# A change to a kernel

A Trainium2 kernel in raw Bass. Each change is traced through the code before it is run; then its result is given, and at the end why.

## The kernel

This version passes the check below. Parts that the changes do not touch are left out, as marked.

~~~python
from contextlib import ExitStack
import concourse.bass as bass
from concourse import mybir
ALU = mybir.AluOpType
ACT = mybir.ActivationFunctionType
AX = mybir.AxisListType
F32 = mybir.dt.float32
F16 = mybir.dt.float16
I32 = mybir.dt.int32
U32 = mybir.dt.uint32
P = 128
EPS = 1e-5
REL = 8
WA, WA_LOG2 = 16, 4
WR, WR_LOG2 = 64, 6
REGS = 32
POOL_SHARE = (2, 5)
FIELDS = 8
AHEAD = 4
FX = 1024.0
ROWS_FIRST = 8
EARLY = 3
class Mark:
    def __init__(self, sem):
        self.sem, self.n = sem, 0
    def up(self, by=1):
        self.n += by
        return self.n
def turn_table(nb, solo):
    pieces, freed, at = [], [("act", 0)] * 6, {"act": 0, "dve": 0}
    for i in range(nb):
        for j0, n in [(i, 1)] + [(j, min(8, nb - j)) for j in range(i + 1, nb, 8)]:
            k = len(pieces)
            pa, pb = 2 * k % 6, (2 * k + 1) % 6
            p = dict(i=i, j0=j0, n=n, pa=pa, pb=pb, free_a=freed[pa], free_b=freed[pb])
            p["a"] = "dve" if k + 1 > solo and (j0 == i or (k + 1) % 3 == 0) else "act"
            at[p["a"]] += 1
            freed[pa] = (p["a"], at[p["a"]])
# ... lines 39 to 46 left out
def gnn_stack(nc, io, out):
    N, D = io["x"].shape
    E = io["src"].shape[0]
    NB = -(-N // P)
    NP = NB * P
    FULL = N // P
    TAILN = N - FULL * P
    T = -(-E // P)
    TB = -(-T // P)
    TFULL = (E // P) // P
    TROWS = E // P - TFULL * P
    TREST = E - (E // P) * P
    TLAST = T - TFULL * P
    NWA = -(-N // WA)
    JA = T + NWA - 1
    JR = T + -(-N // WR) - 1
    H = io["L3_gnn_W1"].shape[2]
    HB = H // P
    CH = 512
    NCH = -(-NP // CH)
    chunk = [(c * CH, min(CH, NP - c * CH)) for c in range(NCH)]
    quads = [range(b, min(b + 4, NB)) for b in range(0, NB, 4)]
    NQ = len(quads)
    G = WR * REL // P
    GN = P // REL
    NW4 = NB * P // WR
    WPB = P // WR
    RR = REL + 1
    GB = WPB * G
    ctx = ExitStack()
    with ctx:
        def sem(name):
            return ctx.enter_context(nc.semaphore(name))
        def sb(name, shape, dt, where=None):
            return (where or ctx).enter_context(nc.sbuf_tensor(name, shape, dt))
        banks = ctx.enter_context(nc.psum_tensor("banks", [P, 8, CH], F32))
        bank = [banks[:, i, :] for i in range(8)]
        pair = [banks[:, 2 * i:2 * i + 2, :].rearrange("p a b -> p (a b)") for i in range(4)]
        ident = sb("ident", [P, P], F32)
# ... lines 86 to 100 left out
        scr_w = nc.dram_tensor("scr_windows", [1, JR], I32, kind="Internal").ap()
        scr_i = nc.dram_tensor("scr_index", [P, 2, JR], I32, kind="Internal").ap()
        scr_c = nc.dram_tensor("scr_code", [P, JR], F32, kind="Internal").ap()
        table1 = nc.dram_tensor("table1", [NP, 2 * D], F16, kind="Internal").ap()
        table2 = nc.dram_tensor("table2", [NP * REL, 2 * D], F16, kind="Internal").ap()
        ROW_NAMES = ["L0_gnn_b1", "L0_gnn_g1", "L0_gnn_beta1", "L0_gnn_b2", "L0_gnn_g2", "L0_gnn_beta2",
                     "L0_gnn_b3", "L0_gnn_g3", "L0_gnn_beta3", "L1_gnn_b", "L3_gnn_b2"]
        ROW = {name: rows[:, k, :] for k, name in enumerate(ROW_NAMES)}
        COL_NAMES = ["L2_gnn_b1", "L2_gnn_g1", "L2_gnn_beta1", "L2_gnn_b2", "L2_gnn_g2", "L2_gnn_beta2"]
        COL = {name: colp[:, k:k + 1] for k, name in enumerate(COL_NAMES)}
# ... lines 111 to 114 left out
        def carve(shape, dt=F32):
            n = 1
            for k in shape[1:]:
                n *= k
            v = flat[0:shape[0], carved[0]:carved[0] + n]
            carved[0] += n
            shape = list(shape)
            if dt == F16:
                shape[-1] *= 2
            if dt != F32:
                v = v.bitcast(dt)
            if len(shape) == 3:
                v = v.rearrange("p (a b) -> p a b", b=shape[2])
            if len(shape) == 4:
                v = v.rearrange("p (a b c) -> p a b c", b=shape[2], c=shape[3])
            assert carved[0] <= NB * NP // 2
            return v
        nlo = zT[:, 0:JA]
        code = zT[:, JA:2 * JA]
        NWORD = -(-JA // FIELDS)
        NGATE = -(-JA // 4)
# ... lines 136 to 148 left out
        S_LO, S_HI, TYPE, D_LO, D_HI, TILE = 0, 1, 2, (3, 5), (4, 6), 7
        piece = carve([P, 8, TB, P // 2], F16)
        NPICK = 5
# ... lines 152 to 162 left out
        LG = 4
        NLO, NHI, NWIN = 8, 8, 8
        AHEAD_LO, AHEAD_HI = 5, 6
        NC = NB * WA
        NG_LO = -(-JA // LG)
        own = ExitStack()
        iota = sb("iota", [P, NC], F16, own)
        minus_iota = sb("minus_iota", [P, P], F16, own)
        lo_hot = sb("lo_hot", [P, NLO, LG, P], F16, own)
        hi_hot = sb("hi_hot", [P, NHI, NC], F16, own)
        own.close()
        dense = ExitStack()
        split = sb("split", [P, NB, 2, D], F16, dense)
        hT = split[:, :, :, :].rearrange("p b s d -> p (b s d)").bitcast(F32)
        weights = sb("weights", [P, 7, D], F32, dense)
        deg = sb("deg", [P, NB], F32, dense)
        dinv = sb("dinv", [P, NB], F32, dense)
        W_NAMES = ["L0_gnn_W1", "L0_gnn_W2", "L0_gnn_W3", "L1_gnn_W", "L2_gnn_W1", "L2_gnn_W2"]
        WT = {name: weights[:, k, :] for k, name in enumerate(W_NAMES)}
        dense.close()
        rel = ExitStack()
        carved[0] = 0
        NG = 6
        NPAIR = 3
        sums = carve([P, NW4, G, D + 1])
        gath = carve([P, NG, D + 1], F16)
        hot = carve([P, NG, G * P // 2], F16)
        iota_r = carve([P, G * P // 2], F16)
        index = carve([P, 2, JR], I32)
        code_r = carve([P, JR])
        win = carve([1, JR], I32)
        place = carve([P, REL, P])
        inv = carve([P, NW4 * G])
        w1 = carve([P, RR * H])
        w2 = carve([P, HB * RR * D])
        w1_r = w1.rearrange("p (r o) -> p r o", o=H)
        w2_r = w2.rearrange("p (h r d) -> p h r d", r=RR, d=D)
        ones_all = carve([P, P])
        parts = carve([P, 2, REL * 2, D // 2], F16)
        w1p = sb("w1p", [P, 2, RR, H], F16, rel)
        w2p = w1.bitcast(F16).rearrange("p (q h r d) -> p q h r d", q=2, h=HB, r=RR)
        rowT = w2.bitcast(F16).rearrange("p (s q r n) -> p s q r n", s=2, q=2, r=RR)
        hTp = sb("hTp", [P, 2, 2, HB, P], F16, rel)
        h32 = sb("h32", [P, HB, P], F32, rel)
        bound = sb("bound", [P, 16], F32, rel)
        boundi = sb("boundi", [P, 4], I32, rel)
        scales = sb("scales", [P, 2, 4], F32, rel)
        unscale = sb("unscale", [P, 8], F32, rel)
        rel.close()
        adj_ctx.close()
        sums_g = sums[:, :, :, :].rearrange("p w g d -> p (w g) d")
        sq1, sqr = zT[:, 0:RR * H], zT[:, RR * H:RR * H + HB * D]
        sq2 = w1p.rearrange("p q r o -> p (q r o)").bitcast(F32)[:, 0:HB * REL * D]
        sqb = h32[:, 0, 0:HB]
        root_out = znode
        PRODUCTS = ((1, 0), (0, 1), (0, 0))
        W2C = REL * D
        assert W2C == 2 * CH
        x_in, param_in, prev_in, plan_out, weight_in = (
            sem(n) for n in ("x_in", "param_in", "prev_in", "plan_out", "weight_in"))
# ... lines 223 to 226 left out
        PARAMS = 16 * (len(ROW_NAMES) + len(COL_NAMES) + HB + 1)
        const_set, cleared, own_dve, own_act, own_pool = (
            sem(n) for n in ("const_set", "cleared", "own_dve", "own_act", "own_pool"))
# ... lines 230 to 242 left out
        pre_split, split_hi, split_lo, summed, z_act, projected, proj_read, normed, norm_act, norm_dve = (
            sem(n) for n in ("pre_split", "split_hi", "split_lo", "summed", "z_act", "projected", "proj_read",
                             "normed", "norm_act", "norm_dve"))
        w_turned, w_set, eps_set = (sem(n) for n in ("w_turned", "w_set", "eps_set"))
        mlp_sum, mlp_out, mlp_scale, mlp_relu, mlp_turned, x_added = (
            sem(n) for n in ("mlp_sum", "mlp_out", "mlp_scale", "mlp_relu", "mlp_turned", "x_added"))
        rel_set, place_set, ones_set, sums_zero = (sem(n) for n in ("rel_set", "place_set", "ones_set", "sums_zero"))
        hot_set, scattered, accumulated = (sem(n) for n in ("hot_set", "scattered", "accumulated"))
        squared, square_sum, bound_set, bound_root, scale_set, w_high, w_low = (
            sem(n) for n in ("squared", "square_sum", "bound_set", "bound_root", "scale_set", "w_high", "w_low"))
        row_scaled, row_turned, row_high, row_low, x_turned, x_high, x_low = (
            sem(n) for n in ("row_scaled", "row_turned", "row_high", "row_low", "x_turned", "x_high", "x_low"))
        hid_sum, hid_relu, hid_high, hid_low, tab_sum, root_sum, tab_high, tab_low, root_read, root_ready = (
            sem(n) for n in ("hid_sum", "hid_relu", "hid_high", "hid_low", "tab_sum", "root_sum", "tab_high", "tab_low",
                             "root_read", "root_ready"))
        placed, place_read = sem("placed"), sem("place_read")
        PICKS = [(0, a0, min(CH, JA - a0)) for a0 in range(0, JA, CH)]
        NADJ = len(PICKS)
        PICKS += [(1, a0, min(CH, JR - a0)) for a0 in range(0, JR, CH)]
        NREL = len(PICKS) - NADJ
        SUMS_OF = ({0: [S_LO], 1: [S_HI], 2: [D_LO[0], D_HI[0]], 3: [TILE]},
                   {0: [S_LO, S_HI], 1: [TYPE], 2: [D_LO[1], D_HI[1]], 3: [TILE]})
        def by_pool(g):
            return g * POOL_SHARE[0] % POOL_SHARE[1] < POOL_SHARE[0]
        def steps_of(g):
            return range(g * LG, min((g + 1) * LG, JA))
        pool_groups = [g for g in range(NG_LO) if by_pool(g)]
        low_at, made = {}, {True: 0, False: 0}
        for g in range(NG_LO):
            made[by_pool(g)] += len(steps_of(g))
            low_at[g] = made[by_pool(g)]
        TURNS = [turn_table(NB, 0), turn_table(NB, 18)]
        AGG = {"L0_1": 0, "L0_2": 1, "L0_3": 2, "L1": 3, "L2": 4}
        def flip(v, n):
            return v[:, 0:n * P].rearrange("p (n q) -> p n q", q=P)
        def bcast(row, n):
            return row.unsqueeze(1).broadcast_to([P, n, D])
        def percol(col):
            return col.unsqueeze(2).broadcast_to([P, col.shape[1], D])
        SQUARES = []
        SQUARES.append(("W1", bank[6], [sq1[:, c:c + H] for c in range(0, RR * H, H)]))
# ... lines 284 to 288 left out
        NB_ODD, NB_EVEN = NB // 2, NB - NB // 2
        LATE = 4 * EARLY
        LATE_ODD = NB_ODD - LATE // 2
        NORM_ACT_LAST = 2 * LATE_ODD + NB_ODD + LATE_ODD + NB_ODD
        NORM_DVE_LAST = 2 * (NB - LATE_ODD) + NB + NB_EVEN + (NB - LATE_ODD) + NB_EVEN
# ... lines 294 to 296 left out
        def _(e):
# ... lines 298 to 326 left out
            for k, name in enumerate(W_NAMES):
                e.dma_start(weights[:, k, :], io[name]).then_inc(weight_in, 16)
            e.wait_ge(summed, NCH * 5)
            e.wait_ge(plan_out, 48 * NREL)
            e.dma_start(index[:, :, :], scr_i).then_inc(list_in, 16)
            e.dma_start(code_r[:, :], scr_c).then_inc(list_in, 16)
            e.dma_start(win[:, :], scr_w).then_inc(list_in, 16)
            e.dma_start(w1_r[:, 0:REL, :], io["L3_gnn_W1"].rearrange("r k o -> k r o")).then_inc(l3_in, 16)
            e.dma_start(w1_r[:, REL, :], io["L3_gnn_root1"]).then_inc(l3_in, 16)
            for h in range(HB):
                e.dma_start(w2_r[:, h, 0:REL, :],
                            io["L3_gnn_W2"][:, h * P:h * P + P, :].rearrange("r k o -> k r o")).then_inc(l3_in, 16)
            e.dma_start(w2_r[:, :, REL, :], io["L3_gnn_root2"].rearrange("(h k) o -> k h o", k=P)).then_inc(l3_in, 16)
            for i, quad in enumerate(quads):
                q0, q1 = quad[0], quad[-1] + 1
# ... lines 342 to 344 left out
            for nb in range(NB):
                s = nb % 2
                e.wait_ge(tab_low, 2 * nb + 2)
                e.dma_start(table2[nb * P * REL:(nb + 1) * P * REL, :].rearrange("(p r) f -> p (r f)", r=REL),
                            parts[:, s, :, :].rearrange("p r d -> p (r d)")).then_inc(table2_out[s], 16)
            n_dve, n_act = 0, 0
            for i, quad in enumerate(quads):
# ... lines 352 to 366 left out
        def _(e):
# ... lines 368 to 390 left out
            for j in range(JA):
# ... lines 392 to 397 left out
                if j % LG == 0:
                    e.wait_ge(low_pool if by_pool(g) else low_dve, low_at[g])
                if j % 2 == 0:
                    e.wait_ge(high, min(j + 2, JA))
# ... lines 402 to 405 left out
            def turn(t):
                pieces, freed = TURNS[t], {"act": back_act[t], "dve": back_dve[t]}
                def count(b):
                    last = [p for p in pieces if p["i"] == b][-1]["row_done"]
                    e.wait_ge(back_act[t], last["act"])
                    if last["dve"]:
                        e.wait_ge(back_dve[t], last["dve"])
                    for h in range(NB):
                        m = e.matmul(bank[7][:, b:b + 1], adj[:, h, b * P:b * P + P], ones16[:, :],
                                     start=(h == 0), stop=(h == NB - 1))
                    if b == NB - 1:
                        m.then_inc(counted[t], 1)
                for p in pieces:
                    i, j0, n = p["i"], p["j0"], p["n"]
                    if j0 == i and i:
                        counts_due = i - 1
                    for who, value in (p["free_a"], p["free_b"]):
                        if value:
                            e.wait_ge(freed[who], value)
                    va, vb = bank[p["pa"]].bitcast(F16), bank[p["pb"]].bitcast(F16)
                    for m in range(n):
                        j = j0 + m
                        w = e.transpose(va[:, m * P:m * P + P], adj[:, i, j * P:j * P + P], ident16[:, :])
                    if j0 != i:
                        for m in range(n):
                            j = j0 + m
                            w = e.transpose(vb[:, m * P:m * P + P], adj[:, j, i * P:i * P + P], ident16[:, :])
                    w.then_inc(turned[t], 1)
                    if j0 + n == NB and i:
                        count(i - 1)
                count(NB - 1)
# ... lines 437 to 461 left out
            def project(a, i):
                W = WT[f"L0_gnn_W{a + 1}"] if a < 3 else weights[:, 6, :]
                if a == 3 and i == 0:
                    e.wait_ge(w_set, 1)
                e.wait_ge(z_act, NCH * a + i + 1)
                for b in quads[i]:
                    m = e.matmul(bank[i][:, b % 4 * P:b % 4 * P + P], zT[:, b * P:b * P + P], W, start=True, stop=True)
                m.then_inc(projected, 1)
            def first_mlp(a, c):
                c0, n = chunk[c]
                e.wait_ge(z_act, NCH * a + c + 1)
                e.matmul(bank[c][:, 0:n], WT["L2_gnn_W1"], zT[:, c0:c0 + n], start=True, stop=True).then_inc(mlp_sum, 1)
# ... lines 474 to 486 left out
            e.wait_ge(degree_read[1], 1)
            e.transpose(bank[7][:, 0:P], WT["L1_gnn_W"], ident[:, :]).then_inc(w_turned, 1)
            aggregate(3, project)
            e.wait_ge(eps_set, 1)
# ... lines 491 to 496 left out
            e.wait_ge(mlp_relu, 4)
            for b in range(NB):
                m = e.transpose(bank[b // 4 % 7][:, b % 4 * P:b % 4 * P + P], cur[:, b * P:b * P + P], ident[:, :])
                if b % 4 == 3 or b == NB - 1:
                    m.then_inc(mlp_turned, 1)
            def scatter(which):
                base = which * JR
                for j in range(JR):
                    s = j % NG
                    uses = which * (-(-(JR - s) // NG)) + j // NG + 1
                    e.wait_ge(gathered[s], 16 * uses)
                    e.wait_ge(hot_set, base + j + 1)
                    if j >= NPAIR:
                        e.wait_ge(accumulated, base + j - NPAIR + 1)
                    ps = pair[j % NPAIR]
                    for g in range(G):
                        for q, (a, b) in enumerate([(D, 2 * D + 1), (0, D)]):
                            m = e.matmul(ps[:, g * CH // 2:g * CH // 2 + b - a], hot[:, s, g * P:g * P + P],
                                         gath[:, s, a:b], start=(q == 0), stop=(q == 1), skip_group_check=True)
                    m.then_inc(scattered, 1)
                    if which == 0 and j >= REGS:
                        between(j - REGS)
            starts = [0, RR, 14, 16, 24]
            bits = {starts[i] + p: (i, p) for i, (_, _, pieces) in enumerate(SQUARES) for p in range(len(pieces))}
            def between(t):
                if t in bits:
                    i, p = bits[t]
                    _, to, pieces = SQUARES[i]
                    if t == 0:
                        e.wait_ge(squared, 4)
                        e.wait_ge(ones_set, 1)
                    if p == 0 and i >= 2:
                        e.wait_ge(bound_set, {2: 2, 3: 1, 4: 3}[i])
                    v = pieces[p]
                    e.matmul(to[:, 0:v.shape[1]], ones_all[:, :], v, start=(p == 0), stop=(p == len(pieces) - 1),
                             skip_group_check=True).then_inc(square_sum, 1)
            def turn_rows(nb):
                g0 = nb * GB
                for h in range(2):
                    e.wait_ge(row_scaled, nb + 1)
                    if nb:
                        e.wait_ge(row_low, 2 * (nb - 1) + h + 1)
                    for q in range(4):
                        m = e.transpose(bank[h][:, q * P:q * P + P], sums_g[:, g0 + 4 * h + q, 0:D], ident[:, :])
                    m.then_inc(row_turned, 1)
                if nb:
                    e.wait_ge(x_low, nb)
                e.transpose(bank[2][:, 0:P], xres[:, nb, :], ident[:, :]).then_inc(x_turned, 1)
            def hidden(nb):
                s = nb % 2
                e.wait_ge(row_low, 2 * nb + 2)
                e.wait_ge(x_low, nb + 1)
                if nb:
                    e.wait_ge(hid_relu, HB * nb)
                for o in range(HB):
                    for i, (wq, zq) in enumerate(PRODUCTS):
                        for r in range(RR):
                            m = e.matmul(bank[3][:, o * P:o * P + P], w1p[:, wq, r, o * P:o * P + P], rowT[:, s, zq, r, :],
                                         start=(i == 0 and r == 0), stop=(i == 2 and r == RR - 1), skip_group_check=True)
                m.then_inc(hid_sum, 1)
# ... lines 557 to 587 left out
            scatter(1)
            e.wait_ge(place_set, WPB * P // WR)
            for nb in range(NB):
                g0, c = nb * GB, nb % 4
# ... lines 592 to 599 left out
        def _(e):
            e.memset(ident[:, :], 0.0).then_inc(const_set, 1)
            e.wait_ge(const_set, 1)
            e.affine_select(out=ident[:, :], in_=ident[:, :], compare_op=ALU.not_equal, fill=1.0, base=0,
                            pattern=[[-1, P]], channel_multiplier=1).then_inc(const_set, 1)
            e.wait_ge(const_set, 2)
            e.tensor_copy(ident16[:, :], ident[:, :]).then_inc(const_set, 1)
            e.memset(ones_row[:, :], 1.0).then_inc(const_set, 1)
            e.memset(ones16[:, :], 1.0).then_inc(const_set, 1)
# ... lines 609 to 614 left out
            e.iota(iota[:, :], pattern=[[1, NC]], base=0, channel_multiplier=0,
                   allow_small_or_imprecise_dtypes=True).then_inc(iotas_set, 1)
            e.iota(minus_iota[:, :], pattern=[[-1, P]], base=0, channel_multiplier=0,
                   allow_small_or_imprecise_dtypes=True).then_inc(iotas_set, 1)
            e.wait_ge(iotas_set, 2)
            e.wait_ge(planned, NADJ)
            for g in pool_groups:
                if g >= NLO:
                    e.wait_ge(crossed, (g - NLO + 1) * LG)
                for j in steps_of(g):
                    k = j % LG
                    e.tensor_scalar(lo_hot[:, g % NLO, k, :], minus_iota[:, :], nlo[:, j:j + 1], None,
                                    ALU.is_equal).then_inc(low_pool, 1)
            e.wait_ge(x_top, 1)
            e.partition_all_reduce(small[:, 7:8], small[:, 6:7], P, bass.bass_isa.ReduceOp.max).then_inc(x_max, 1)
            e.wait_ge(summed, NCH * 5)
            e.memset(gath[:, :, :], 1.0).then_inc(rel_set, 1)
            e.iota(iota_r[:, :], pattern=[[1, G * P]], base=0, channel_multiplier=0,
                   allow_small_or_imprecise_dtypes=True).then_inc(rel_set, 1)
            e.memset(place[:, :, :], 0.0).then_inc(own_pool, 1)
            e.wait_ge(own_pool, 1)
            for a in range(0, P, WR):
                for w in range(WPB):
                    e.tensor_copy(place[a:a + WR, w * G:(w + 1) * G, w * WR:(w + 1) * WR],
                                  ident[a:a + WR, a:a + WR].unsqueeze(1).broadcast_to([WR, G, WR])).then_inc(place_set, 1)
                    e.wait_ge(place_set, a // WR * WPB + w + 1)
            e.memset(ones_all[:, :], 1.0).then_inc(ones_set, 1)
            e.memset(sums[:, :, :, :], 0.0).then_inc(sums_zero, 1)
            def gather(which, table):
                base = which * JR
                for j in range(JR):
                    s = j % NG
                    if base + j >= NG:
                        e.wait_ge(scattered, base + j - NG + 1 if j >= NG else base)
                    e.indirect_dma_start(
                        gath[:, s, 0:2 * D], None, table,
                        bass.IndirectOffsetOnAxis(ap=index[:, which, j:j + 1].bitcast(U32), axis=0)).then_inc(gathered[s], 16)
            e.wait_ge(list_in, 48)
            e.wait_ge(rel_set, 2)
            e.wait_ge(table1_out, 16 * NQ)
            gather(0, table1)
            for nb in range(NB):
                e.wait_ge(row_turned, 2 * nb + 2)
                e.memset(sums_g[:, nb * GB:(nb + 1) * GB, :], 0.0).then_inc(sums_zero, 1)
            for s in range(2):
                e.wait_ge(table2_out[s], 16 * ((NB - s + 1) // 2))
            gather(1, table2)
        @block.scalar
        def _(e):
            for k, name in enumerate(ROW_NAMES):
                e.dma_start(rows[:, k, :],
                            io[name].rearrange("(a d) -> a d", a=1).broadcast_to([P, D])).then_inc(param_in, 16)
            for k, name in enumerate(COL_NAMES):
                e.dma_start(colp[:, k:k + 1], io[name].rearrange("(d a) -> d a", a=1)).then_inc(param_in, 16)
            for h in range(HB):
                e.dma_start(colp[:, 8 + h:9 + h],
                            io["L3_gnn_b1"][h * P:h * P + P].rearrange("(d a) -> d a", a=1)).then_inc(param_in, 16)
            e.dma_start(colp[:, 10:11],
                        io["L2_gnn_eps"].rearrange("(a d) -> a d", a=1).broadcast_to([P, 1])).then_inc(param_in, 16)
            dst2 = io["dst"][0:(E // P) * P].rearrange("(t e) -> t e", e=P)[:, P - 1:P]
            e.wait_ge(cleared, 4)
# ... lines 676 to 713 left out
            def turn(t):
                for k, p in enumerate(TURNS[t]):
                    i, j0, n = p["i"], p["j0"], p["n"]
                    if "act" in (p["a"], p["b"]):
                        e.wait_ge(turned[t], k + 1)
                    if p["a"] == "act":
                        e.activation(adj[:, j0:j0 + n, i * P:i * P + P], flip(bank[p["pa"]].bitcast(F16), n),
                                     ACT.Copy).then_inc(back_act[t], 1)
                    if p["b"] == "act":
                        e.activation(adj[:, i, j0 * P:(j0 + n) * P], bank[p["pb"]].bitcast(F16)[:, 0:n * P],
                                     ACT.Copy).then_inc(back_act[t], 1)
            def sqrt(n):
                e.wait_ge(var_set, roots.n + 1)
                e.activation(root[:, 1, 0:n], root[:, 0, 0:n], ACT.Sqrt).then_inc(root_set, 1)
                roots.up()
            def split_high(src, quad, scale):
                q0, q1 = quad[0], quad[-1] + 1
                e.activation(split[:, q0:q1, 0, :], src[:, q0:q1, :],
                             ACT.Copy if isinstance(scale, float) else ACT.Identity, scale=scale).then_inc(split_hi, 1)
                splits.up()
            def z_rows(a, chunks, unscale_):
                func = ACT.Copy if isinstance(unscale_, float) else ACT.Identity
                for c in chunks:
                    c0, n = chunk[c]
                    e.wait_ge(summed, NCH * a + c + 1)
                    e.activation(zT[:, c0:c0 + n], bank[c][:, 0:n], func, scale=unscale_).then_inc(z_act, 1)
            def normalize(dst, src, quad):
                for b in quad:
                    if b % 2:
                        e.activation(dst[:, b, :], src[:, b, :], ACT.Identity, bias=nmr[:, b:b + 1],
                                     scale=rstd[:, b:b + 1]).then_inc(norm_act, 1)
                        normals.up()
# ... lines 746 to 824 left out
            e.activation(sqb, colp[:, 8:8 + HB], ACT.Square).then_inc(squared, 1)
            e.activation(sqr.rearrange("p (h d) -> p h d", d=D), w2_r[:, :, REL, :], ACT.Square).then_inc(squared, 1)
            e.activation(sq2.rearrange("p (h c) -> p h c", h=HB), w2_r[:, :, 0:REL, :].rearrange("p h r d -> p h (r d)"),
                         ACT.Square).then_inc(squared, 1)
            e.wait_ge(bound_set, 6)
            e.activation(bound[:, 12:16], bound[:, 8:12], ACT.Sqrt).then_inc(bound_root, 1)
            e.wait_ge(scale_set, 1)
# ... lines 832 to 836 left out
            def turn_rows(nb):
                s = nb % 2
                for h in range(2):
                    v = bank[h][:, :].rearrange("p (r n) -> p r n", n=WR)
                    hi = rowT[:, s, 0, 0:REL, h * WR:(h + 1) * WR]
                    e.wait_ge(row_turned, 2 * nb + h + 1)
                    if h == 0 and nb >= 2:
                        e.wait_ge(hid_sum, nb - 1)
                    e.activation(hi, v, ACT.Copy).then_inc(row_high, 1)
                e.wait_ge(x_turned, nb + 1)
                e.activation(rowT[:, s, 0, REL, :], bank[2][:, 0:P], ACT.Copy, scale=FX).then_inc(x_high, 1)
            def hidden(nb):
                s = nb % 2
                e.wait_ge(hid_sum, nb + 1)
                if nb:
                    e.wait_ge(hid_low, nb)
                for o in range(HB):
                    e.activation(h32[:, o, :], bank[3][:, o * P:o * P + P], ACT.Relu, bias=unscale[:, 4 + o:5 + o],
                                 scale=unscale[:, 0:1]).then_inc(hid_relu, 1)
                e.wait_ge(hid_relu, HB * (nb + 1))
                if nb >= 2:
                    e.wait_ge(root_sum, nb - 1)
                e.activation(hTp[:, s, 0, :, :], h32[:, :, :], ACT.Copy).then_inc(hid_high, 1)
            def table_rows(nb):
                s = nb % 2
                for y in range(2):
                    rows2 = parts[:, s, 8 * y:8 * y + 8, :].rearrange("p (r q) d -> p r q d", q=2)
                    e.wait_ge(tab_sum, 2 * nb + y + 1)
                    if nb >= 2 and y == 0:
                        e.wait_ge(table2_out[s], 16 * (nb // 2))
                    e.activation(rows2[:, :, 0, :], bank[4 + y].rearrange("p (r d) -> p r d", d=D), ACT.Identity,
                                 scale=unscale[:, 2:3]).then_inc(tab_high, 1)
# ... lines 869 to 882 left out
        def _(e):
# ... lines 884 to 901 left out
            def low_high(v, lo, hi):
                e.wait_ge(own_dve, own.n)
                e.tensor_scalar(v_i[:, 1, :, :], v, P - 1, None, ALU.bitwise_and).then_inc(own_dve, 1)
                a = own.up()
                e.wait_ge(own_dve, a)
                e.tensor_copy(piece[:, lo, :, :], v_i[:, 1, :, :]).then_inc(own_dve, 1)
                own.up()
                e.tensor_tensor(piece[:, hi, :, :], v, v_i[:, 1, :, :], ALU.subtract).then_inc(own_dve, 1)
                own.up()
# ... lines 911 to 946 left out
            def expand(c):
                k, a0, n = PICKS[c]
                W = (WA, WR)[k]
                sets = bank[4 * (c % 2):4 * (c % 2) + 4]
                st = steps[:, a0:a0 + n]
                PLACE, GE, IN, WIN, X, Y = (exp_f[:, i, 0:n] for i in range(6))
# ... lines 953 to 1036 left out
            def high_hot(j):
                if j < JA:
                    if j >= NHI:
                        e.wait_ge(crossed, j - NHI + 1)
                    e.tensor_scalar(hi_hot[:, j % NHI, :], iota[:, :], code[:, j:j + 1], None,
                                    ALU.is_equal).then_inc(high, 1)
            def low_hots(g):
                if g < NG_LO and not by_pool(g):
                    if g >= NLO:
                        e.wait_ge(crossed, (g - NLO + 1) * LG)
                    for j in steps_of(g):
                        e.tensor_scalar(lo_hot[:, g % NLO, j % LG, :], minus_iota[:, :], nlo[:, j:j + 1], None,
                                        ALU.is_equal).then_inc(low_dve, 1)
# ... lines 1050 to 1065 left out
            def turn(t):
                for k, p in enumerate(TURNS[t]):
                    i, j0, n = p["i"], p["j0"], p["n"]
                    if "dve" in (p["a"], p["b"]):
                        e.wait_ge(turned[t], k + 1)
                    if p["a"] == "dve":
                        e.tensor_copy(adj[:, j0:j0 + n, i * P:i * P + P],
                                      flip(bank[p["pa"]].bitcast(F16), n)).then_inc(back_dve[t], 1)
                    if p["b"] == "dve":
                        e.tensor_copy(adj[:, i, j0 * P:(j0 + n) * P],
                                      bank[p["pb"]].bitcast(F16)[:, 0:n * P]).then_inc(back_dve[t], 1)
            def take_degrees(t):
                e.wait_ge(counted[t], 1)
                e.tensor_copy(deg[:, :], bank[7][:, 0:NB]).then_inc(degree_read[t], 1)
                e.wait_ge(degree_read[t], 1)
# ... lines 1081 to 1095 left out
            def stats_of(src, quad, at):
                for b in quad:
                    e.wait_ge(own_dve, at[b])
                    e.bn_stats(stats[:, b, :], src[:, b, :]).then_inc(own_dve, 1)
                    own.up()
                e.wait_ge(own_dve, own.n)
                for b in quad:
                    e.bn_aggr(mv[:, b, :], stats[:, b, :]).then_inc(own_dve, 1)
                    own.up()
            def norm_params(b0=0, b1=NB):
                e.wait_ge(own_dve, own.n)
                rsqrt(rstd[:, b0:b1], mv[:, b0:b1, 1], EPS)
                e.scalar_tensor_tensor(out=nmr[:, b0:b1], in0=mv[:, b0:b1, 0], scalar=-1.0, in1=rstd[:, b0:b1],
                                       op0=ALU.mult, op1=ALU.mult).then_inc(normed, 1)
                e.wait_ge(normed, norms.up())
            def normalize(dst, src, quad, both=True):
                for b in quad:
                    if b % 2 and both:
                        normal_acts.up()
                    else:
                        e.tensor_scalar(dst[:, b, :], src[:, b, :], rstd[:, b:b + 1], nmr[:, b:b + 1], ALU.mult,
                                        ALU.add).then_inc(norm_dve, 1)
                        normals.up()
            def split_low(src, quad, scale):
                q0, q1 = quad[0], quad[-1] + 1
                e.wait_ge(split_hi, highs.up())
                e.scalar_tensor_tensor(out=split[:, q0:q1, 1, :], in0=src[:, q0:q1, :], scalar=scale,
                                       in1=split[:, q0:q1, 0, :], op0=ALU.mult, op1=ALU.subtract).then_inc(split_lo, 1)
                lows.up()
            def power_scale(k, top):
                e.wait_ge(own_dve, own.n)
                e.tensor_scalar(small[:, k:k + 1], top, 2.0 ** -100, 2.0 ** 110, ALU.max, ALU.min).then_inc(own_dve, 1)
                e.wait_ge(own_dve, own.up())
                e.tensor_scalar(smalli[:, 0:1], small[:, k:k + 1].bitcast(I32), 0x7F800000, None,
                                ALU.bitwise_and).then_inc(own_dve, 1)
                e.wait_ge(own_dve, own.up())
                e.tensor_scalar(small[:, k + 1:k + 2], smalli[:, 0:1].bitcast(F32), 2.0 ** -14, None,
                                ALU.mult).then_inc(own_dve, 1)
                e.wait_ge(own_dve, own.up())
                e.reciprocal(small[:, k:k + 1], small[:, k + 1:k + 2]).then_inc(own_dve, 1)
                own.up()
# ... lines 1137 to 1208 left out
                if layer < 3:
                    for i in range(EARLY):
                        split_low(znode, quads[i], scale)
                for i in range(NQ - 2, NQ):
                    stats_of(znode, quads[i], ats[i - NQ + 2])
                norm_params(LATE, NB)
                for i in range(EARLY, NQ):
                    relu_rows(layer, i)
                    if layer < 3:
                        split_low(znode, quads[i], scale)
            turn(1)
            take_degrees(1)
            e.wait_ge(w_turned, 1)
            e.tensor_copy(weights[:, 6, :], bank[7][:, 0:P]).then_inc(w_set, 1)
            norm_params()
            for quad in quads:
                normalize(xres, znode, quad)
                e.wait_ge(norm_act, normal_acts.n)
                e.wait_ge(norm_dve, normals.n)
                split_low(xres, quad, FX)
            def with_bias(i):
                at, quad = {}, quads[i]
                e.wait_ge(projected, projections.up())
                for b in quad:
                    e.scalar_tensor_tensor(out=znode[:, b, :], in0=ROW["L1_gnn_b"], scalar=deg[:, b:b + 1],
                                           in1=bank[i][:, b % 4 * P:b % 4 * P + P], op0=ALU.mult,
                                           op1=ALU.add).then_inc(own_dve, 1)
                    e.wait_ge(own_dve, own.up())
                    v = e.tensor_tensor(znode[:, b, :], znode[:, b, :], xres[:, b, :], ALU.add)
                    if b == quad[-1]:
                        v.then_inc(proj_read, 1)
                        e.wait_ge(proj_read, reads.up())
                    else:
                        v.then_inc(own_dve, 1)
                        own.up()
                    at[b] = own.n
                return at
            for i in range(EARLY):
                stats_of(znode, quads[i], with_bias(i))
# ... lines 1248 to 1252 left out
            ats = [with_bias(i) for i in range(NQ - 2, NQ)]
            e.tensor_scalar(weights[:, 6, :], ident[:, :], colp[:, 10:11], FX, ALU.mult, ALU.mult).then_inc(eps_set, 1)
            e.wait_ge(norm_dve, normals.n)
            for i in range(EARLY):
# ... lines 1257 to 1287 left out
                                bank[i % 7][:, 0:n * P].rearrange("p (b d) -> p b d", d=P), ALU.add).then_inc(own_dve, 1)
                own.up()
            a = own.n
            for quad in quads:
                stats_of(xres, quad, {b: a for b in quad})
            norm_params()
            for quad in quads:
                normalize(xres, xres, quad)
                e.wait_ge(norm_act, normal_acts.n)
                e.wait_ge(norm_dve, normals.n)
                split_low(xres, quad, FX)
            def one_hot(which, j):
                s, base = j % NG, which * JR
                if base + j >= NG:
                    e.wait_ge(scattered, base + j - NG + 1 if j >= NG else base)
                e.tensor_scalar(hot[:, s, :], iota_r[:, :], code_r[:, j:j + 1], None, ALU.is_equal).then_inc(hot_set, 1)
            def relation_sums(which, factor):
                base = which * JR
                for j in range(AHEAD):
                    one_hot(which, j)
                for j in range(JR):
                    ps = pair[j % NPAIR]
                    if j % REGS == 0:
                        n = min(REGS, JR - j)
                        e.load(regs[0:n], win[0:1, j:j + n])
                    e.wait_ge(scattered, base + j + 1)
                    if j:
                        e.wait_ge(accumulated, base + j)
                    c = e.snap(regs[j % REGS], min_val=0, max_val=NW4 - 1)
                    a = sums[:, bass.ds(c, 1), :, :].rearrange("p o g d -> p (o g) d")
                    e.tensor_tensor(a, a, ps[:, :].rearrange("p (g d) -> p g d", g=G)[:, :, 0:D + 1],
                                    ALU.add).then_inc(accumulated, 1)
                    if j + AHEAD < JR:
                        one_hot(which, j + AHEAD)
                    if which == 0 and j >= REGS:
                        between(j - REGS)
                cnt = sums[:, :, :, D].rearrange("p w g -> p (w g)")
                e.wait_ge(accumulated, base + JR)
                e.tensor_scalar(inv[:, :], cnt, 1.0, None, ALU.max).then_inc(own_dve, 1)
                e.wait_ge(own_dve, own.up())
                e.reciprocal(inv[:, :], inv[:, :]).then_inc(own_dve, 1)
                e.wait_ge(own_dve, own.up())
                e.tensor_scalar(inv[:, :], inv[:, :], factor, None, ALU.mult).then_inc(own_dve, 1)
                e.wait_ge(own_dve, own.up())
            SUMMED = {}
# ... lines 1333 to 1336 left out
            def between(t):
                if t == 10:
                    e.wait_ge(square_sum, SUMMED["W1"])
                    e.tensor_reduce(bound[:, 8:9], bank[6][:, 0:H], AX.X, ALU.add).then_inc(bound_set, 1)
                elif t == 12:
                    e.wait_ge(square_sum, SUMMED["B1"])
                    e.tensor_reduce(bound[:, 1:2], bank[7][:, 0:HB], AX.X, ALU.add).then_inc(bound_set, 1)
                elif t == 13:
                    e.wait_ge(bound_set, 2)
                    e.scalar_tensor_tensor(out=bound[:, 2:3], in0=bound[:, 8:9], scalar=float(RR * D), in1=bound[:, 1:2],
                                           op0=ALU.mult, op1=ALU.add).then_inc(own_dve, 1)
# ... lines 1348 to 1353 left out
                elif t in (19, 21):
                    q = (t - 19) // 2
                    e.tensor_reduce(bound[:, 5 + q:6 + q], bank[7 - q][:, :], AX.X, ALU.add).then_inc(bound_set, 1)
                elif t == 26:
                    e.wait_ge(square_sum, SUMMED["R2"])
                    e.tensor_reduce(bound[:, 7:8], bank[7][:, 0:HB * D], AX.X, ALU.add).then_inc(bound_set, 1)
                elif t == 27:
                    e.wait_ge(bound_set, 5)
                    e.tensor_reduce(bound[:, 10:11], bound[:, 5:8], AX.X, ALU.add).then_inc(own_dve, 1)
                    own.up()
# ... lines 1364 to 1371 left out
                elif t == 30:
                    e.wait_ge(own_dve, own.n)
                    e.tensor_tensor(bound[:, 11:12], bound[:, 9:10], bound[:, 0:1], ALU.mult).then_inc(bound_set, 1)
                elif t == 32:
                    e.wait_ge(bound_root, 1)
# ... lines 1377 to 1420 left out
            def scale_rows(nb):
                g0 = nb * GB
                e.tensor_tensor(sums_g[:, g0:g0 + GB, 0:D], sums_g[:, g0:g0 + GB, 0:D],
                                inv[:, g0:g0 + GB].unsqueeze(2).broadcast_to([P, GB, D]), ALU.mult).then_inc(row_scaled, 1)
            e.wait_ge(sums_zero, 1)
            e.wait_ge(list_in, 48)
            e.wait_ge(rel_set, 2)
            relation_sums(0, 1.0)
            def turn_rows(nb):
                s = nb % 2
                for h in range(2):
                    v = bank[h][:, :].rearrange("p (r n) -> p r n", n=WR)
                    hi, lo = (rowT[:, s, q, 0:REL, h * WR:(h + 1) * WR] for q in range(2))
                    e.wait_ge(row_high, 2 * nb + h + 1)
                    e.tensor_tensor(lo, v, hi, ALU.subtract).then_inc(row_low, 1)
                e.wait_ge(x_high, nb + 1)
                e.scalar_tensor_tensor(out=rowT[:, s, 1, REL, :], in0=bank[2][:, 0:P], scalar=FX, in1=rowT[:, s, 0, REL, :],
                                       op0=ALU.mult, op1=ALU.subtract).then_inc(x_low, 1)
            def hidden(nb):
                s = nb % 2
                e.wait_ge(hid_high, nb + 1)
                e.tensor_tensor(hTp[:, s, 1, :, :], h32[:, :, :], hTp[:, s, 0, :, :], ALU.subtract).then_inc(hid_low, 1)
            def table_rows(nb):
                s = nb % 2
                for y in range(2):
                    rows2 = parts[:, s, 8 * y:8 * y + 8, :].rearrange("p (r q) d -> p r q d", q=2)
                    e.wait_ge(tab_high, 2 * nb + y + 1)
                    e.scalar_tensor_tensor(out=rows2[:, :, 1, :], in0=bank[4 + y].rearrange("p (r d) -> p r d", d=D),
                                           scalar=unscale[:, 2:3], in1=rows2[:, :, 0, :], op0=ALU.mult,
                                           op1=ALU.subtract).then_inc(tab_low, 1)
                e.wait_ge(root_sum, nb + 1)
                e.scalar_tensor_tensor(out=root_out[:, nb, :], in0=bank[6][:, 0:P], scalar=unscale[:, 1:2],
                                       in1=ROW["L3_gnn_b2"], op0=ALU.mult, op1=ALU.add).then_inc(root_read, 1)
# ... lines 1454 to 1487 left out
_INS = ['x', 'src', 'dst', 'edge_type_8'] + [f"L0_gnn_{p}{i}" for i in (1, 2, 3) for p in ("W", "b", "g", "beta")] + \
# ... lines 1489 to 1491 left out
def kernel(**inputs):
# ... lines 1493 to 1498 left out
    for name in _INS:
        a = _np.ascontiguousarray(inputs[name])
        arrays[f"in_{name}_dram"] = a
        io[name] = nc.dram_tensor(f"in_{name}_dram", a.shape, _mybir.dt.from_np(a.dtype), kind="ExternalInput").ap()
    x = arrays["in_x_dram"]
    out = nc.dram_tensor("out_0_dram", x.shape, _mybir.dt.from_np(x.dtype), kind="ExternalOutput").ap()
# ... lines 1505 to 1508 left out
~~~

## The check

Each version is built for the chip and then run in the instruction-level simulator with its race detector on. The run must end, and the outputs must be finite and agree with the reference within bounds. A version can fail by a data race, a semaphore race, a deadlock, NaN or inf, wrong values, a read of memory that it has not written, or a refusal by the build. The simulator fills memory that was never written with NaN and refuses most reads of bytes that still belong to an earlier tile.

## Change 1, to the kernel above

~~~diff
--- before.py
+++ after.py
@@ -16,7 +16,7 @@
 REGS = 32
 POOL_SHARE = (2, 5)
 FIELDS = 8
-AHEAD = 4
+AHEAD = 6
 FX = 1024.0
 ROWS_FIRST = 8
 EARLY = 3
@@ -182,27 +182,27 @@
         dense.close()
         rel = ExitStack()
         carved[0] = 0
-        NG = 6
-        NPAIR = 3
+        NG, NH = 12, 8
+        PAIR_FROM = 128
         sums = carve([P, NW4, G, D + 1])
         gath = carve([P, NG, D + 1], F16)
-        hot = carve([P, NG, G * P // 2], F16)
+        hot = carve([P, NH, G * P // 2], F16)
         iota_r = carve([P, G * P // 2], F16)
         index = carve([P, 2, JR], I32)
         code_r = carve([P, JR])
         win = carve([1, JR], I32)
-        place = carve([P, REL, P])
         inv = carve([P, NW4 * G])
         w1 = carve([P, RR * H])
         w2 = carve([P, HB * RR * D])
         w1_r = w1.rearrange("p (r o) -> p r o", o=H)
         w2_r = w2.rearrange("p (h r d) -> p h r d", r=RR, d=D)
-        ones_all = carve([P, P])
         parts = carve([P, 2, REL * 2, D // 2], F16)
         w1p = sb("w1p", [P, 2, RR, H], F16, rel)
         w2p = w1.bitcast(F16).rearrange("p (q h r d) -> p q h r d", q=2, h=HB, r=RR)
         rowT = w2.bitcast(F16).rearrange("p (s q r n) -> p s q r n", s=2, q=2, r=RR)
         hTp = sb("hTp", [P, 2, 2, HB, P], F16, rel)
+        place = sb("place", [P, REL, P], F32, rel)
+        ones_all = sb("ones_all", [P, P], F32, rel)
         h32 = sb("h32", [P, HB, P], F32, rel)
         bound = sb("bound", [P, 16], F32, rel)
         boundi = sb("boundi", [P, 4], I32, rel)
@@ -262,6 +262,11 @@
         NREL = len(PICKS) - NADJ
         SUMS_OF = ({0: [S_LO], 1: [S_HI], 2: [D_LO[0], D_HI[0]], 3: [TILE]},
                    {0: [S_LO, S_HI], 1: [TYPE], 2: [D_LO[1], D_HI[1]], 3: [TILE]})
+        def pair_of(which, j):
+            if which == 0 and j < PAIR_FROM:
+                return j % 3, j - 3
+            j0 = 0 if which else PAIR_FROM
+            return (j - j0) % 4, j - 4 if which or j >= PAIR_FROM + 4 else PAIR_FROM - 1
         def by_pool(g):
             return g * POOL_SHARE[0] % POOL_SHARE[1] < POOL_SHARE[0]
         def steps_of(g):
@@ -506,12 +511,15 @@
                     uses = which * (-(-(JR - s) // NG)) + j // NG + 1
                     e.wait_ge(gathered[s], 16 * uses)
                     e.wait_ge(hot_set, base + j + 1)
-                    if j >= NPAIR:
-                        e.wait_ge(accumulated, base + j - NPAIR + 1)
-                    ps = pair[j % NPAIR]
+                    k, emptied = pair_of(which, j)
+                    if which == 0 and j == PAIR_FROM:
+                        e.wait_ge(bound_set, 6)
+                    if emptied >= 0:
+                        e.wait_ge(accumulated, base + emptied + 1)
+                    ps = pair[k]
                     for g in range(G):
                         for q, (a, b) in enumerate([(D, 2 * D + 1), (0, D)]):
-                            m = e.matmul(ps[:, g * CH // 2:g * CH // 2 + b - a], hot[:, s, g * P:g * P + P],
+                            m = e.matmul(ps[:, g * CH // 2:g * CH // 2 + b - a], hot[:, j % NH, g * P:g * P + P],
                                          gath[:, s, a:b], start=(q == 0), stop=(q == 1), skip_group_check=True)
                     m.then_inc(scattered, 1)
                     if which == 0 and j >= REGS:
@@ -1218,14 +1226,14 @@
                         split_low(znode, quads[i], scale)
             turn(1)
             take_degrees(1)
-            e.wait_ge(w_turned, 1)
-            e.tensor_copy(weights[:, 6, :], bank[7][:, 0:P]).then_inc(w_set, 1)
             norm_params()
             for quad in quads:
                 normalize(xres, znode, quad)
                 e.wait_ge(norm_act, normal_acts.n)
                 e.wait_ge(norm_dve, normals.n)
                 split_low(xres, quad, FX)
+            e.wait_ge(w_turned, 1)
+            e.tensor_copy(weights[:, 6, :], bank[7][:, 0:P]).then_inc(w_set, 1)
             def with_bias(i):
                 at, quad = {}, quads[i]
                 e.wait_ge(projected, projections.up())
@@ -1297,16 +1305,16 @@
                 e.wait_ge(norm_dve, normals.n)
                 split_low(xres, quad, FX)
             def one_hot(which, j):
-                s, base = j % NG, which * JR
-                if base + j >= NG:
-                    e.wait_ge(scattered, base + j - NG + 1 if j >= NG else base)
+                s, base = j % NH, which * JR
+                if base + j >= NH:
+                    e.wait_ge(scattered, base + j - NH + 1 if j >= NH else base)
                 e.tensor_scalar(hot[:, s, :], iota_r[:, :], code_r[:, j:j + 1], None, ALU.is_equal).then_inc(hot_set, 1)
             def relation_sums(which, factor):
                 base = which * JR
                 for j in range(AHEAD):
                     one_hot(which, j)
                 for j in range(JR):
-                    ps = pair[j % NPAIR]
+                    ps = pair[pair_of(which, j)[0]]
                     if j % REGS == 0:
                         n = min(REGS, JR - j)
                         e.load(regs[0:n], win[0:1, j:j + n])
~~~

### Trace

1. The hunks, in order.
 - `AHEAD` 4→6: lookahead of `one_hot` on DVE.
 - Carving: `NG` 6→12 (`gath`, `gathered[s]`), `hot` now has `NH` = 8 slots. `place` and `ones_all` leave the carved `flat` area and become `sb` tensors in `rel`, after `hTp` and before `h32`. `NPAIR` goes, `PAIR_FROM` = 128 comes.
 - `pair_of`: three PSUM pairs below j = 128 of pass 0, four afterwards (pair 3 is banks 6 and 7).
 - PE `scatter`: uses `pair_of`, adds a wait on `bound_set` 6, indexes `hot` by `j % NH`.
 - DVE: the copy to `weights[:, 6, :]` from bank 7 (`w_turned`, `w_set`) moves behind the `xres` normalisation.
 - DVE `one_hot` and `relation_sums`: `NH` slots and `pair_of`.

2. `hot` ring. DVE issues `one_hot` 0 to 5 first, then j+6 in trip j. For j+6 ≥ 8 it waits `scattered >= j+6-8+1`, that is j-1. Trip 2 makes entry 8 and waits for 1; slot 0 was last read by scatter 0. DVE already waited for `scattered` 3 in trip 2. In pass 1 entries 0 to 5 wait for `base`, all scatters of pass 0. PE waits `hot_set >= base+j+1`, and entry j was issued in trip j-6. No cycle and no early overwrite.

3. `gath` ring. Pool's gather 12 waits `scattered >= 1`, slot 0. In pass 1, j < 12 waits for `base`. PE's `uses` is `which*ceil((JR-s)/12) + j//12 + 1` times 16, the right count for slot s. Each slot has its own semaphore. The creation of `gathered` is left out; `NG` is set above it. Closed as far as printed.

4. Pairs. At j = 127 the pair is 127 % 3 = 1, waiting on accumulation 124. At j = 128: pair 0, `emptied` = 127, so `accumulated >= 128`. That covers every earlier accumulation. j = 131 takes pair 3 and waits for 128 likewise; j = 132 takes pair 0 and waits for 129. DVE's accumulation 127 needs only `scattered` 128, already issued. No cycle.

5. Do the square sums in banks 6 and 7 still live when pair 3 is used? The increments of `bound_set` are t = 10, 12, 19, 21, 26 and 30, six in all. The reads of banks 6 and 7 end at t = 26, trip 58. The new `bound_set >= 6` is met near trip 62, well before 128. Some lines of `between` are left out, and the printed ones close this. In pass 1, j = 3 uses pair 3 with no accumulation wait, but PE waits `hot_set` for `base+4`, which DVE issues behind its `root_read` of bank 6.

6. Carved space. `gath` grows 774→1548 words, `hot` 1536→2048, while `place` (1024) and `ones_all` (128) leave. The net is +1286-1152 = +134 words, 536 bytes per partition. The assert in `carve` cannot be totalled without N and E; growth is small.

7. The moved `w_set` copy. PE waits `w_set` only inside `project(3, 0)`, after `z_act`, which follows aggregation 3. That aggregation needs the `split_low` results, which DVE now produces before the copy. PE's transpose into bank 7 waits `degree_read[1]`, which comes earlier. No cycle: DVE's `normalize` and `split_low` wait on ACT and itself only. `weights[:, 6, :]` is still written before `project` reads it.

8. Now the new address of `place`. `own` is closed, then `dense` is opened and closed, then `rel` is opened, so `rel` starts where `dense` starts. Carves allocate nothing. Bytes per partition, with D = 128, H = 256, HB = 2, RR = 9:
 - `w1p`: 2*9*256*2 = 9216, so [0, 9216).
 - `hTp`: 2*2*2*128*2 = 2048, so [9216, 11264).
 - `place`: 8*128*4 = 4096, so [11264, 15360).
 - `ones_all`: 512, so [15360, 15872).
 (D follows from `W2C == 2*CH`, and from bank slices of width P holding W; H = 256 matches the `starts` and the two columns `colp[:, 8:10]` before column 10.)

9. What lies there in `dense`? `split` is NB*2*128*2 = 512*NB bytes, and `weights` follows with 7*512 = 3584. `L2_gnn_W1` is k = 4, at [512*NB+2048, 512*NB+2560); `L2_gnn_W2` is the next 512. For NB = 20: [12288, 12800) and [12800, 13312), inside `place`. For NB = 24: [14336, 14848) and [14848, 15360), also inside. N is not printed. For NB from 18 to 24 both matrices are wholly inside `place`, and `LATE` = 12 with `NQ - 2` past `EARLY` puts NB at 17 or more. At NB = 17, W2 is at [11264, 11776), still inside. Above NB = 22, the tail of `split`/`hT` is overlapped too.

10. Is `weights` dead when Pool writes `place`? Pool's order is printed whole: `e.wait_ge(summed, NCH * 5)`, memset of `gath`, iota, `e.memset(place[:, :, :], 0.0)`, then the copies of `ident` and the memset of `ones_all`. The only condition on other engines is `summed` 5*NCH, the end of the fifth aggregation (`"L2": 4`).

11. PE reads afterwards: `first_mlp(a, c)` waits `z_act >= NCH*a + c + 1` and then runs `e.matmul(bank[c][:, 0:n], WT["L2_gnn_W1"], ...)`. With a = 4, the last chunk's `z_act` is incremented by ACT only after `summed >= NCH*4 + NCH`. That is the same value that releases Pool. So at least the last chunk's matmul reads `weights[:, 4, :]` after Pool has been released, and nothing makes Pool wait for `mlp_sum`.

12. Could another semaphore close it? `own_pool` and `place_set` are Pool's own. The memset is not held by `list_in`; that wait comes later. The overview page of the Trainium skill states that engines run independently, ordered only through semaphores, and that unsynced access to the same memory is a hazard. Before the change `place` lay in the area of `adj`, whose last reader is the aggregation, so `summed` covered it. That cover does not extend to `weights`.

13. `ones_all` at [15360, 15872) has the same single wait. At NB = 24 it falls on `weights[:, 6, :]`, the eps matrix. The later `h32`, `bound` and `scales` shift up by 4608 bytes and are written late.

14. Weighing: the rings, the pair switch and the moved copy close. The fault is the Pool memset of `place` unordered against PE's reads of the L2 MLP weights, present on every schedule as an unordered pair. It would also zero weights and give wrong values, but the race detector should report the conflict first. The forecast is a data race in SBUF.

Verdict before the run: it fails with a data race (chance of passing: 4 in 100).

### Result

The version failed with a data race.

~~~text
RaceCondition: Single-core race (core 0)
WRITE(place) without proper synchronization with prior op READ(weights) which is PE instruction #5520, but this WRITE is only synchronized with PE instructions through #5519.
Prior Instruction I-19164 :  PE Matmult wait:S[z_act]>=34 out=[dt.float32@banks_set+2560:[[4096, 128], [1, 512]]] in=[dt.float32@zT_set+2560:[[3200, 128], [1, 512]], dt.float32@weights_set+512:[[896, 128], [1, 128]]] start_tensor_calc=True stop_tensor_calc=True tile_size=(128, 128) tile_position=(0, 0)  update:S[mlp_sum]++1
Current Instruction I-40560 :  PL Memset out=[dt.float32@place_set:[[1024, 128], [1, 1024]]] mode=Const constant=0  update:S[own_pool]++1
~~~

## Trying a fix

Step 11 found it: `z_act` 34 is chunk 5, reading `weights[:, 4, :]`; Pool is ordered only through PE #5519. With NB = 25, `place` also covers the `split` tail and `ones_all` covers W2. Since `split` likely feeds table1, both need `table1_out` at `16 * NQ`, not merely `mlp_sum`.

~~~diff
--- before.py
+++ after.py
@@ -640,4 +640,6 @@
             e.iota(iota_r[:, :], pattern=[[1, G * P]], base=0, channel_multiplier=0,
                    allow_small_or_imprecise_dtypes=True).then_inc(rel_set, 1)
+            e.memset(sums[:, :, :, :], 0.0).then_inc(sums_zero, 1)
+            e.wait_ge(table1_out, 16 * NQ)
             e.memset(place[:, :, :], 0.0).then_inc(own_pool, 1)
             e.wait_ge(own_pool, 1)
@@ -648,5 +650,4 @@
                     e.wait_ge(place_set, a // WR * WPB + w + 1)
             e.memset(ones_all[:, :], 1.0).then_inc(ones_set, 1)
-            e.memset(sums[:, :, :, :], 0.0).then_inc(sums_zero, 1)
             def gather(which, table):
                 base = which * JR
~~~

The last table1 store follows the L2 MLP and the final split, so its completion orders Pool after the old readers of `weights` and `split`. `sums` is cleared before the wait, so DVE is not held. Both constants are still set before `gather(0, table1)`, so PE's `ones_set` wait cannot close a cycle. Space is unchanged. The risk is a left-out wait that needs `place_set` earlier, or another fault in the shifted tensors; it looks modest. Chance of passing: 84 in 100.

The patched version passed the check.

The run confirms that the new order passes the check; the patched version was not run on a chip. The patch cures the fault and keeps the change. "both need `table1_out`" is too strong: `ones_all` misses `split`, so for it a wait behind the W2 matmuls would do. That the last table1 store follows the MLP, and that the table1 stores read `split`, rests on left-out lines. Both constants are now set only after the table1 stores have completed; `gather(0, table1)` follows them in Pool's order, as it did before.

## Why change 1 failed

The deciding rule comes from the Trainium skill's overview page: engines run in parallel and are ordered only through semaphores. Before the change, `place` and `ones_all` lay in the carved area, likely that of `adj`, where the wait for `summed` covered the last aggregation. That wait does not cover the L2 matmuls that follow. On a chip nothing holds Pool back either, so weights can be overwritten before PE reads them (not run).

The trace in hindsight. The forecast was right; steps 9 to 11 decided it. One detail is false: step 7 puts PE's `w_set` wait after `z_act`, but `project` waits for `w_set` first. The conclusion stands, because the DVE work that the copy was moved behind waits on ACT and DVE only, and the `w_turned` transpose comes before `aggregate(3, project)`. Step 9 left NB open and worked its examples up to 24. With NB = 25, `L2_gnn_W1` is the top 512 bytes of `place`, and the second conflict, which step 13 put at the eps matrix, falls on `L2_gnn_W2`. The patched version orders both. The message names chunk 5, not the last chunk 6; "at least" in step 11 allows it. Step 5 rests partly on the left-out part of `between` and the order before pass 1, step 3 on the creation of `gathered`, step 12 on the definition of `flat`. The patched version keeps the rings, pairs and moved copy, and the check raised nothing against them.

To carry over. When a buffer moves from one reused memory area to another, work out in bytes what lay at the new address and check that its first write is ordered after the last reads and writes of those bytes, not only after those at the old address.
